# A change to a kernel

A Trainium2 kernel in raw Bass for eight cores. Each change is traced through the code before it is run; then its result is given, and at the end why.

## The inputs

From the reference program:

~~~python
kernel_name = 'mk_hybrid_d2_jaxref_1024_d737d4'
~~~

The reference program's inputs, by name, type and shape, before any split over the cores:

~~~text
L0_attn_a_x: float32 [8, 2048, 1024]
L0_attn_a_W_qkv: float32 [3072, 1024]
L0_attn_a_W_out: float32 [1024, 1024]
L0_attn_a_b_out: float32 [1024]
L0_attn_b_W_q: float32 [1024, 1024]
L0_attn_b_W_k: float32 [1024, 1024]
L0_attn_b_W_v: float32 [1024, 1024]
L0_attn_b_W_o: float32 [1024, 1024]
L0_attn_b_k_lod1: float32 [64, 2048]
L0_attn_b_v_lod1: float32 [64, 2048]
L0_attn_b_k_lod2: float32 [64, 2048]
L0_attn_b_v_lod2: float32 [64, 2048]
L0_ffn_w12: float32 [8, 2048, 1024]
L0_ffn_w3: float32 [8, 1024, 1024]
L0_ffn_shared_w1: float32 [4096, 1024]
L0_ffn_shared_w2: float32 [4096, 1024]
L0_ffn_shared_w3: float32 [1024, 4096]
L0_ffn_router_w: float32 [8, 1024]
L0_ffn_expert_bias: float32 [8]
L1_attn_a_W_DQ: float32 [1024, 32]
L1_attn_a_b_DQ: float32 [32]
L1_attn_a_W_UQ: float32 [32, 1024]
L1_attn_a_b_UQ: float32 [1024]
L1_attn_a_W_DKV: float32 [1024, 32]
L1_attn_a_b_DKV: float32 [32]
L1_attn_a_W_UK: float32 [32, 1024]
L1_attn_a_b_UK: float32 [1024]
L1_attn_a_W_UV: float32 [32, 1024]
L1_attn_a_b_UV: float32 [1024]
L1_attn_a_W_QR: float32 [32, 256]
L1_attn_a_b_QR: float32 [256]
L1_attn_a_W_KR: float32 [1024, 32]
L1_attn_a_b_KR: float32 [32]
L1_attn_a_W_O: float32 [1024, 1024]
L1_attn_a_b_O: float32 [1024]
L1_attn_b_Wq_w: float32 [1024, 1024]
L1_attn_b_Wq_b: float32 [1024]
L1_attn_b_Wk_w: float32 [1024, 1024]
L1_attn_b_Wk_b: float32 [1024]
L1_attn_b_Wv_w: float32 [1024, 1024]
L1_attn_b_Wv_b: float32 [1024]
L1_attn_b_Wo_w: float32 [1024, 1024]
L1_attn_b_Wo_b: float32 [1024]
L1_ffn_ln_gamma: float32 [1024]
L1_ffn_ln_beta: float32 [1024]
L1_ffn_mu: float32 [1024, 16, 16]
L1_ffn_scale: float32 [1]
L1_ffn_w1: float32 [16, 1024, 256]
L1_ffn_b1: float32 [16, 256]
L1_ffn_w2: float32 [16, 256, 1024]
L1_ffn_b2: float32 [16, 1024]
~~~

## The kernel

This version passes the check below. Parts that the changes do not touch are left out, as marked.

~~~python
# ... lines 1 to 6 stand in the diff
F32 = mybir.dt.float32
BF16 = mybir.dt.bfloat16
AF = mybir.ActivationFunctionType
ALU = mybir.AluOpType
AX = mybir.AxisListType
BF = ml_dtypes.bfloat16
D = 1024
N = 2048
NT = N // 128
DC = D // 128
NBIG = 80.0
BAND_OFF = 2048
STEP_OFF = 2432
ENGINES = ("tensor", "vector", "scalar", "gpsimd", "sync")
ALL_STEPS = ("l0a", "moe", "l0b", "moe", "l1a", "smoe", "l1b", "smoe")
def _f(a):
    return np.ascontiguousarray(np.asarray(a), dtype=np.float32)
def prep_weights(I):
    W = {}
    wqkv = np.asarray(I["L0_attn_a_W_qkv"])
    wr = wqkv.reshape(16, 3, 64, 1024)
    W["l0a_wqkvT"] = _f(np.concatenate([wr[:, 0].reshape(1024, 1024),
# ... lines 29 to 35 stand in the diff
    sw2 = np.asarray(I["L0_ffn_shared_w2"])
    sw3 = np.asarray(I["L0_ffn_shared_w3"])
    w12T = [np.ascontiguousarray(w12[e].T) for e in range(8)]
# ... lines 39 to 74 left out
    W["l1b_bq_col"] = _f(np.asarray(I["L1_attn_b_Wq_b"]).reshape(8, 128).T)
    W["l1b_wkT"] = _f(np.asarray(I["L1_attn_b_Wk_w"]).T)
    W["l1b_bk_col"] = _f(np.asarray(I["L1_attn_b_Wk_b"]).reshape(8, 128).T)
# ... lines 78 to 84 stand in the diff
    W["sm_scale"] = _f(np.asarray(I["L1_ffn_scale"]).reshape(1, 1))
    W["sm_w1"] = _f(I["L1_ffn_w1"])
    W["sm_b1"] = _f(np.asarray(I["L1_ffn_b1"]).reshape(16, 1, 256))
# ... lines 88 to 118 left out
    dqk = u - BAND_OFF - r
    W["mask_band"] = ((dqk >= 0) & (dqk <= 511)).astype(BF)
    u2 = np.arange(4992)[None, :]
# ... lines 122 to 160 stand in the diff
        return self._emit("vector", fn, "dve", wait)
    def s(self, fn, wait=None):
        return self._emit("scalar", fn, "act", wait)
    def g(self, fn, wait=None):
        return self._emit("gpsimd", fn, "gp", wait)
    def dma(self, fn, wait=None, q="sync", sem=None):
        return self._emit(q, fn, sem or ("Dsy" if q == "sync" else "Dgp"), wait)
    def dwait(self, tok, eng=None):
        s, cc = tok
        eng = eng or ("sync" if s == "Dsy" else "gpsimd")
        self._emit(eng, None, None, [tok])
    def mmgroup(self, entries):
        last = None
        nn = len(entries)
# ... lines 175 to 187 stand in the diff
        self.flush(self.blk)
    def flush(self, blk):
        for en in ENGINES:
            items = self.q[en]
            if not items:
# ... lines 193 to 207 stand in the diff
def _sbt(nc, name, shape, dt):
    _UNIQ[0] += 1
    return nc.sbuf_tensor(f"{name}_{_UNIQ[0]}", shape, dt)
def _pst(nc, name, shape, dt):
    _UNIQ[0] += 1
    return nc.psum_tensor(f"{name}_{_UNIQ[0]}", shape, dt)
def make_ctx(nc, es, p, W, io_names):
    c = Ctx()
    c.nc, c.es, c.p, c.W = nc, es, p, W
    c.hbm = {}
    for name, arr in W.items():
        dt = BF16 if arr.dtype == BF else F32
        c.hbm[name] = nc.dram_tensor(name, list(arr.shape), dt, kind="ExternalInput").ap()
    for name, shape, kind in io_names:
        c.hbm[name] = nc.dram_tensor(name, shape, F32, kind=kind).ap()
    sb = lambda nm, sh, dt=F32: es.enter_context(_sbt(nc, "S_" + nm, sh, dt))
    c.sb = sb
    c.xT = [sb(f"xT{i}", [128, N]) for i in range(DC)]
# ... lines 226 to 244 stand in the diff
def load_slab(c, hbm_name, dst_tiles, row0, nrows, col0, cols, idx0=None, dcol0=0):
    p = c.p
    tok = None
    for i in range(nrows // 128):
        src = c.hbm[hbm_name]
        if idx0 is not None:
            src = src[idx0]
        tok = p.dma(lambda e, i=i, src=src: e.dma_start(
            out=dst_tiles[i][:, dcol0:dcol0 + cols],
            in_=src[row0 + 128 * i:row0 + 128 * (i + 1), col0:col0 + cols]), q="gpsimd")
    return tok
def load_small(c, hbm_name, dst_ap):
    return c.p.dma(lambda e, dst_ap=dst_ap: e.dma_start(out=dst_ap, in_=c.hbm[hbm_name]))
def emit_ln2(c, src, out, gcol=None, bcol=None):
    p, nc = c.p, c.nc
    src_bf = (src is c.yT)
    with scope(c) as _oses:
        row2 = _oses.enter_context(_sbt(nc, "lnrow2", [1, 2048], F32))
        row3 = _oses.enter_context(_sbt(nc, "lnrow3", [1, 2048], F32))
        _emit_ln2_body(c, src, out, gcol, bcol, row2, row3)
def _emit_ln2_body(c, src, out, gcol, bcol, row2, row3):
    p, nc = c.p, c.nc
    src_bf = (src is c.yT)
    with scope(c) as ses:
        E = ses.enter_context
# ... lines 270 to 278 left out
        for i in range(DC):
            b = i % 2
            if src_bf:
                mt = src[i]
                cp = None
            else:
                mt = mirc[b]
                cp = p.s(lambda e, i=i, b=b: e.activation(mirc[b][:], src[i][:], AF.Copy),
# ... lines 287 to 290 left out
            for nb in range(4):
                sl = slice(512 * nb, 512 * (nb + 1))
                p.t(lambda e, mt=mt, sl=sl, i=i: e.matmul(
                    ps_sum[:, sl], c.ones_col_bf[:], mt[:, sl],
                    start=(i == 0), stop=(i == DC - 1)), wait=[cp])
                last = p.t(lambda e, b=b, sl=sl, i=i: e.matmul(
                    ps_sq[:, sl], c.ones_col_bf[:], sqc[b][:, sl],
                    start=(i == 0), stop=(i == DC - 1)), wait=[sq])
# ... lines 299 to 313 left out
    with scope(c) as ses:
        E = ses.enter_context
# ... lines 316 to 320 left out
        for row, dst in ((row2, repR), (row3, repMR)):
# ... lines 322 to 329 left out
        for i in range(DC):
            st = src[i]
            dv = p.v(lambda e, st=st: e.tensor_mul(tscr[:], st[:], repR[:]))
            if gcol is None:
                p.g(lambda e, i=i: e.tensor_sub(out[i][:], tscr[:], repMR[:]), wait=[dv])
                p.bar(("vector", "gpsimd"))
            else:
                gv = p.g(lambda e: e.tensor_sub(uscr[:], tscr[:], repMR[:]), wait=[dv])
                p.v(lambda e, i=i: e.tensor_scalar(out[i][:], uscr[:],
                                                   gcol[:, i:i + 1], bcol[:, i:i + 1],
# ... lines 340 to 354 stand in the diff
        E = ses.enter_context
        sqb = E(_sbt(nc, "nb_sq", [128, N], BF16))
        r1 = E(_sbt(nc, "nb_r1", [1, 2], F32))
        psn = E(_pst(nc, "nb_ps", [1, N], F32))
        pb = E(_pst(nc, "nb_pb", [128, 2], F32))
        lastmm = None
        for j, tiles in enumerate((qtiles, ktiles)):
            ntl = len(tiles)
            for t, tl in enumerate(tiles):
                pp = tl.shape[0]
                sq = p.s(lambda e, tl=tl, pp=pp: e.activation(sqb[0:pp, :], tl[:],
                                                              AF.Square), wait=[lastmm])
                for nb in range(4):
                    sl = slice(512 * nb, 512 * (nb + 1))
                    lastmm = p.t(lambda e, pp=pp, sl=sl, t=t, ntl=ntl: e.matmul(
                        psn[:, sl], c.ones_col_bf[0:pp, 0:1], sqb[0:pp, sl],
                        start=(t == 0), stop=(t == ntl - 1)), wait=[sq])
            p.bar(("tensor", "vector"))
            p.v(lambda e, j=j: e.tensor_reduce(r1[:, j:j + 1], psn[:], AX.X, ALU.max))
            p.bar(("tensor", "vector"))
        p.v(lambda e: e.tensor_mul(r1[:, 0:1], r1[:, 0:1], r1[:, 1:2]))
        p.bar(("vector", "scalar"))
        p.s(lambda e: e.activation(r1[:, 0:1], r1[:, 0:1], AF.Ln))
        p.bar(("vector", "scalar"))
        p.s(lambda e: e.activation(r1[:, 0:1], r1[:, 0:1], AF.Exp, scale=0.5))
        p.bar(("vector", "scalar"))
        p.v(lambda e: e.tensor_scalar(r1[:, 0:1], r1[:, 0:1], 2.0, None, ALU.add))
        p.bar(("vector",))
        p.v(lambda e: e.tensor_scalar(r1[:, 1:2], r1[:, 0:1], NBIG, None, ALU.add))
        p.bar(("tensor", "vector"))
        for j in range(2):
            p.t(lambda e, j=j: e.matmul(pb[:, j:j + 1], c.ones_row[0:1, 0:128],
                                        r1[:, j:j + 1], start=True, stop=True))
# ... lines 388 to 592 stand in the diff
        E = ses.enter_context
        gatesT = E(_sbt(nc, "mgT", [8, N], BF16))
        grep = E(_sbt(nc, "mgrep", [128, N], F32))
        xe = [E(_sbt(nc, f"mxe{i}", [128, N], BF16)) for i in range(DC)]
        wsl = [E(_sbt(nc, f"mw{i}", [128, 512], BF16)) for i in range(DC)]
# ... lines 598 to 608 left out
        tok = load_small(c, "sel8", sel8[:])
        tok = load_slab(c, "moe_routerT", rsl, 0, D, 0, 8)
        tok2 = load_small(c, "moe_ebias_row", erow[:])
        p.dwait(tok)
        p.dwait(tok2)
        p.barall()
        with scope(c) as rses:
            rps = rses.enter_context(_pst(nc, "mrp", [128, 8], F32))
# ... lines 617 to 648 left out
        for ex in range(12):
# ... lines 650 to 662 left out
            for i in range(DC):
                tokw3 = p.dma(lambda e, i=i, ex=ex: e.dma_start(
                    out=w3sl[i][:], in_=c.hbm["moe_w3T"][ex, 128 * i:128 * (i + 1), :]),
                    q="gpsimd", sem="Dgw")
            with scope(c) as ases:
# ... lines 668 to 676 left out
                for ch in range(9):
                    if ch < 8:
                        tok = None
                        for i in range(DC):
                            tok = p.dma(lambda e, i=i, ch=ch, ex=ex: e.dma_start(
# ... lines 682 to 684 left out
                                q="gpsimd", sem=("Dga" if ch % 2 == 0 else "Dgb"),
                                wait=([slab_rd.get(ch - 2)] if i == 0 else None))
# ... lines 687 to 691 left out
                    for nb in range(4):
# ... lines 693 to 707 left out
                        sv = p.s(lambda e, b=b: e.activation(silu[:], pa1[b][:],
                                                             AF.Silu),
                                 wait=[l1, a2rd.get(j - 1)])
# ... lines 711 to 744 left out
def emit_outproj(c, wo_name, ao, rows0, nrows, with_bias_row=None, add_y=False):
# ... lines 746 to 748 left out
        E = ses.enter_context
        wos = [E(_sbt(nc, f"opw{i}", [128, D], BF16)) for i in range(nch)]
        brow = E(_sbt(nc, "opbr", [1, D], F32))
        tok = None
# ... lines 753 to 761 left out
        pps = [E(_pst(nc, f"opp{i}", [128, 512], F32)) for i in range(2)]
        done = {}
# ... lines 764 to 784 left out
def emit_l0b(c):
    p, nc = c.p, c.nc
    SC = 1.0 / 8.0
    HG, gd = 4, 256
    with scope(c) as ses:
        E = ses.enter_context
# ... lines 791 to 794 left out
        ao = [E(_sbt(nc, f"bo{i}", [128, N], BF16)) for i in range(2)]
        va = [E(_sbt(nc, f"bv{i}", [128, HG * 65], BF16)) for i in range(NT)]
        pt = [E(_sbt(nc, f"bp{i}", [128, 512], BF16)) for i in range(2)]
        wsl = [E(_sbt(nc, f"bw{i}", [128, gd], BF16)) for i in range(DC)]
# ... lines 799 to 805 left out
        mstep = sin2
# ... lines 807 to 810 left out
        tok = load_small(c, "ebig2", eb2[:])
# ... lines 812 to 1055 left out
    src = c.hbm[hbm_name]
    if idx0 is not None:
        src = src[idx0]
    return c.p.dma(lambda e, src=src, dst_ap=dst_ap: e.dma_start(out=dst_ap, in_=src),
                   q="gpsimd")
def emit_l1a(c):
    p, nc = c.p, c.nc
    SC = float(1.0 / np.sqrt(160.0))
    HG = 2
    with scope(c) as ses:
        E = ses.enter_context
# ... lines 1067 to 1085 left out
        tok = load_cast(c, "l1a_wqr", wqr[0:32, :])
# ... lines 1087 to 1240 left out
def emit_smoe(c):
    p, nc = c.p, c.nc
    with scope(c) as ses:
        E = ses.enter_context
        gcol = E(_sbt(nc, "sgc", [128, 8], F32))
        bcol = E(_sbt(nc, "sbc", [128, 8], F32))
        sscal = E(_sbt(nc, "ssc", [1, 1], F32))
        tok = load_small(c, "sm_gamma_col", gcol[:])
        tok = load_small(c, "sm_beta_col", bcol[:])
        tok = load_small(c, "sm_scale", sscal[:])
        p.dwait(tok)
        p.barall()
        emit_ln2(c, c.yT, c.yT, gcol=gcol, bcol=bcol)
# ... lines 1254 to 1265 left out
        tok = load_slab(c, "sm_mu", musb, 0, D, 0, 256)
# ... lines 1267 to 1455 left out
        with scope(c) as eses:
# ... lines 1457 to 1467 left out
            for ex in range(16):
# ... lines 1469 to 1475 left out
                p.dwait(tok2)
# ... lines 1477 to 1522 left out
        with scope(c) as oses:
            pps = [oses.enter_context(_pst(nc, f"sop{i}", [128, 512], F32))
                   for i in range(2)]
            done = {}
            for j in range(DC * 4):
                dc, nb = j // 4, j % 4
# ... lines 1529 to 1536 left out
                done[j] = p.v(lambda e, dc=dc, sl=sl, b=b: e.tensor_add(
                    c.xT[dc][:, sl], c.xT[dc][:, sl], pps[b][:]), wait=[last])
        p.barall()
# ... lines 1540 to 1555 stand in the diff
    elif stp == "l0b":
        emit_ln2(c, c.xT, c.yT)
        emit_l0b(c)
    elif stp == "l1a":
        emit_ln2(c, c.xT, c.yT)
        emit_l1a(c)
    elif stp == "smoe":
# ... lines 1563 to 1570 stand in the diff
            c.p.v(lambda e, i=i: e.tensor_copy(c.xT[i][:], c.yT[i][:]))
        c.p.barall()
        c.p.seal()
    else:
        raise ValueError(stp)
def build_program(W, steps):
    nc = bass.Bass("TRN2", target_bir_lowering=False)
    with ExitStack() as es:
# ... lines 1579 to 1583 left out
        tok = None
# ... lines 1585 to 1587 left out
        p.dwait(tok)
        p.barall()
        p.seal()
        for stp in steps:
            emit_step(c, stp)
        tok = None
        for i in range(DC):
            tok = p.dma(lambda e, i=i: e.dma_start(
                out=c.hbm["xout"][128 * i:128 * (i + 1), :], in_=c.xT[i][:]),
                wait=[("dve", p.cnt.get("dve", 0)), ("act", p.cnt.get("act", 0))])
        p.dwait(tok)
        p.seal()
    return nc
def kernel(**inputs):
    _ = (inputs["L0_attn_b_v_lod1"], inputs["L0_attn_b_k_lod2"],
         inputs["L0_attn_b_v_lod2"])
    W = prep_weights(inputs)
# ... lines 1605 to 1615 left out
~~~

## The check

Each version is built for the chip and then run in the instruction-level simulator with its race detector on. The run must end, and the outputs must be finite and agree with the reference within bounds. A version can fail by a data race, a semaphore race, a deadlock, NaN or inf, wrong values, a read of memory that it has not written, or a refusal by the build. The simulator fills memory that was never written with NaN and refuses most reads of bytes that still belong to an earlier tile.

## Change 1, to the kernel above

~~~diff
--- before.py
+++ after.py
@@ -1,6 +1,6 @@
 import numpy as np
 import ml_dtypes
-from contextlib import ExitStack
+from contextlib import ExitStack, contextmanager
 import concourse.bass as bass
 import concourse.mybir as mybir
 from concourse.bass_utils import run_bass_kernel_spmd
@@ -29,7 +29,7 @@
                                         wr[:, 1].reshape(1024, 1024),
                                         wr[:, 2].reshape(1024, 1024)], 0).T)
     W["l0a_woutT"] = _f(np.asarray(I["L0_attn_a_W_out"]).T)
-    W["l0a_bout_row"] = _f(np.asarray(I["L0_attn_a_b_out"]).reshape(1, 1024))
+    W["l0a_bout_col"] = _f(np.asarray(I["L0_attn_a_b_out"]).reshape(8, 128).T)
     w12 = np.asarray(I["L0_ffn_w12"])
     w3 = np.asarray(I["L0_ffn_w3"])
     sw1 = np.asarray(I["L0_ffn_shared_w1"])
@@ -78,7 +78,7 @@
     W["l1b_wvT"] = _f(np.asarray(I["L1_attn_b_Wv_w"]).T)
     W["l1b_bv_row"] = _f(np.asarray(I["L1_attn_b_Wv_b"]).reshape(1, 1024))
     W["l1b_woT"] = _f(np.asarray(I["L1_attn_b_Wo_w"]).T)
-    W["l1b_bo_row"] = _f(np.asarray(I["L1_attn_b_Wo_b"]).reshape(1, 1024))
+    W["l1b_bo_col"] = _f(np.asarray(I["L1_attn_b_Wo_b"]).reshape(8, 128).T)
     W["sm_mu"] = _f(np.asarray(I["L1_ffn_mu"]).reshape(1024, 256))
     W["sm_gamma_col"] = _f(np.asarray(I["L1_ffn_ln_gamma"]).reshape(8, 128).T)
     W["sm_beta_col"] = _f(np.asarray(I["L1_ffn_ln_beta"]).reshape(8, 128).T)
@@ -122,39 +122,53 @@
     W["mask_step"] = ((u2 - STEP_OFF - r) >= 0).astype(BF)
     return W
 class P:
+    ENG = {"tensor": "pe", "vector": "dve", "scalar": "act", "gpsimd": "gp"}
+    CHAIN = {"vector": "dve", "scalar": "act", "gpsimd": "gp"}
     def __init__(self, nc, es):
         self.nc = nc
         self.es = es
         self.q = {e: [] for e in ENGINES}
         self.sems = {}
         self.cnt = {}
+        self.passed = {e: {} for e in ENGINES}
     def sem(self, name):
         if name not in self.sems:
             self.sems[name] = self.es.enter_context(self.nc.semaphore(name))
             self.cnt[name] = 0
         return self.sems[name]
-    CHAIN = {"vector": "dve", "scalar": "act", "gpsimd": "gp"}
+    def put(self, eng, fn, inc, wait):
+        w = []
+        for it in wait:
+            if it is None:
+                continue
+            self.sem(it[0])
+            if self.passed[eng].get(it[0], 0) >= it[1]:
+                continue
+            self.passed[eng][it[0]] = it[1]
+            w = [x for x in w if x[0] != it[0]] + [it]
+        tok = None
+        if inc:
+            self.sem(inc)
+            self.cnt[inc] += 16 if inc.startswith("D") else 1
+            tok = (inc, self.cnt[inc])
+        self.q[eng].append((fn, inc, w))
+        return tok
+    def mm(self, fn, wait=(), inc=True):
+        return self.put("tensor", fn, "pe" if inc else None, wait)
+    def ve(self, fn, wait=()):
+        return self.put("vector", fn, "dve", wait)
+    def sc(self, fn, wait=()):
+        return self.put("scalar", fn, "act", wait)
+    def po(self, fn, wait=()):
+        return self.put("gpsimd", fn, "gp", wait)
     def _emit(self, eng, fn, inc, wait):
         w = []
         ch = self.CHAIN.get(eng)
         if ch is not None and fn is not None and inc == ch:
             prev = self.cnt.get(ch, 0)
             if prev > 0:
-                self.sem(ch)
                 w.append((ch, prev))
-        for it in (wait or []):
-            if it is None:
-                continue
-            s, cc = it
-            self.sem(s)
-            w.append((s, cc))
-        newc = None
-        if inc:
-            self.sem(inc)
-            self.cnt[inc] += 16 if inc.startswith("D") else 1
-            newc = self.cnt[inc]
-        self.q[eng].append((fn, inc, w))
-        return (inc, newc) if inc else None
+        return self.put(eng, fn, inc, w + list(wait or []))
     def t(self, fn, wait=None):
         return self._emit("tensor", fn, "pe", wait)
     def v(self, fn, wait=None):
@@ -175,13 +189,17 @@
         for i, (fn, w) in enumerate(entries):
             last = self.t(lambda e, fn=fn, i=i: fn(e, i == 0, i == nn - 1), wait=w)
         return last
+    def group(self, fns, wait=()):
+        nn = len(fns)
+        tok = None
+        for i, fn in enumerate(fns):
+            tok = self.mm(lambda e, fn=fn, i=i: fn(e, i == 0, i == nn - 1),
+                          wait if i == 0 else (), inc=(i == nn - 1))
+        return tok
     def bar(self, engines=("tensor", "vector", "scalar", "gpsimd")):
-        waits = [(s, cc) for s, cc in self.cnt.items()
-                 if cc > 0 and not s.startswith("bar_")]
-        for s, _ in waits:
-            self.sem(s)
+        waits = [(s, cc) for s, cc in self.cnt.items() if cc > 0]
         for en in engines:
-            self.q[en].append((None, None, list(waits)))
+            self.put(en, None, None, waits)
     def barall(self):
         self.bar(ENGINES)
     def seal(self):
@@ -193,15 +211,26 @@
                 continue
             def runner(e, items=items):
                 for fn, inc, waits in items:
-                    for s, cc in waits:
+                    ahead = waits if fn is None else waits[:-1]
+                    for s, cc in ahead:
                         e.wait_ge(self.sems[s], cc)
-                    if fn is not None:
-                        ins = fn(e)
-                        if inc is not None:
-                            ins.then_inc(self.sems[inc],
-                                         16 if inc.startswith("D") else 1)
+                    if fn is None:
+                        continue
+                    ins = fn(e)
+                    if waits:
+                        ins._wait_ge(self.sems[waits[-1][0]], waits[-1][1])
+                    if inc is not None:
+                        ins.then_inc(self.sems[inc], 16 if inc.startswith("D") else 1)
             getattr(blk, en)(runner)
             self.q[en] = []
+@contextmanager
+def scope(c):
+    es = ExitStack()
+    try:
+        yield es
+    finally:
+        c.p.seal()
+        es.close()
 class Ctx:
     pass
 _UNIQ = [0]
@@ -226,19 +255,30 @@
     c.yT = [sb(f"yT{i}", [128, N], BF16) for i in range(DC)]
     c.ident = sb("ident", [128, 128], BF16)
     c.ones_col_bf = sb("ones_col_bf", [128, 1], BF16)
-    c.ones_row = sb("ones_row", [1, 2048])
     c.ones_row_bf = sb("ones_row_bf", [1, 128], BF16)
-    c.row1 = sb("row1", [1, 2048])
+    c.ones_bf = sb("ones_bf", [128, 128], BF16)
+    c.tri = sb("tri", [128, 128], BF16)
     c.negb = sb("negb", [128, 2])
-    c.srec = sb("srec", [128, 1024])
-    c.epscol = sb("epscol", [1, 1])
+    c.epscol = sb("epscol", [128, 1])
     return c
+@contextmanager
+def old_rows(c):
+    with scope(c) as es:
+        c.ones_row = es.enter_context(_sbt(c.nc, "ones_row", [1, 2048], F32))
+        c.row1 = es.enter_context(_sbt(c.nc, "row1", [1, 2048], F32))
+        c.srec = es.enter_context(_sbt(c.nc, "srec", [128, 1024], F32))
+        tok = c.p.dma(lambda e: e.dma_start(out=c.ones_row[:], in_=c.hbm["ones_row"]))
+        c.p.dwait(tok)
+        c.p.barall()
+        yield
 def load_consts(c):
     p = c.p
     p.v(lambda e: e.memset(c.epscol[:], 1e-5))
-    tok = None
+    p.v(lambda e: e.memset(c.ones_bf[:], 1.0))
+    tok = p.dma(lambda e: e.dma_start(
+        out=c.tri[:], in_=c.hbm["mask_step"][:, STEP_OFF:STEP_OFF + 128]))
     for nm, dst in (("ident_bf", c.ident), ("ones_col_bf", c.ones_col_bf),
-                    ("ones_row", c.ones_row), ("ones_row_bf", c.ones_row_bf)):
+                    ("ones_row_bf", c.ones_row_bf)):
         tok = p.dma(lambda e, nm=nm, dst=dst: e.dma_start(out=dst[:], in_=c.hbm[nm]))
     p.dwait(tok)
     p.barall()
@@ -340,15 +380,6 @@
                                                    ALU.mult, ALU.add), wait=[gv])
                 p.bar(("vector", "gpsimd", "scalar"))
     p.barall()
-from contextlib import contextmanager
-@contextmanager
-def scope(c):
-    es = ExitStack()
-    try:
-        yield es
-    finally:
-        c.p.seal()
-        es.close()
 def emit_negB(c, qtiles, ktiles, dh_total):
     p, nc = c.p, c.nc
     with scope(c) as ses:
@@ -388,205 +419,347 @@
         p.bar(("tensor", "vector"))
         p.v(lambda e: e.tensor_scalar_mul(c.negb[:], pb[:], -1.0))
     p.barall()
-def emit_attn_std(c, cfg):
+class Bank:
+    def __init__(self, ap):
+        self.ap = ap
+        self.free = []
+def ln_bufs(c, E):
+    L = Ctx()
+    L.xb = [E(_sbt(c.nc, f"nxb{i}", [128, 512], BF16)) for i in range(4)]
+    L.sq = [E(_sbt(c.nc, f"nsq{i}", [128, 512], BF16)) for i in range(4)]
+    L.xm = [E(_sbt(c.nc, f"nxm{i}", [128, 512], F32)) for i in range(3)]
+    L.mean = E(_sbt(c.nc, "nmean", [128, 512], F32))
+    L.msq = E(_sbt(c.nc, "nmsq", [128, 512], F32))
+    L.rs = E(_sbt(c.nc, "nrs", [128, 512], F32))
+    L.xbfree = [None] * 4
+    L.sqfree = [None] * 4
+    L.xmfree = [None] * 3
+    L.meanfree = None
+    L.msqfree = None
+    L.rsfree = None
+    L.k = 0
+    L.kx = 0
+    L.done = []
+    return L
+def ln_stats(c, L, nb, bsum, bsq, xtok):
+    p = c.p
+    sl = slice(512 * nb, 512 * (nb + 1))
+    for i in range(DC):
+        r = L.k % 4
+        L.k += 1
+        cb = p.ve(lambda e, r=r, i=i: e.tensor_copy(L.xb[r][:], c.xT[i][:, sl]),
+                  [xtok, L.xbfree[r]])
+        sq = p.sc(lambda e, r=r, i=i: e.activation(L.sq[r][:], c.xT[i][:, sl], AF.Square),
+                  [xtok, L.sqfree[r]])
+        L.xbfree[r] = p.mm(lambda e, r=r, i=i: e.matmul(
+            bsum.ap, c.ones_bf[:], L.xb[r][:], start=(i == 0), stop=(i == DC - 1)),
+            [cb] + (bsum.free if i == 0 else []))
+        L.sqfree[r] = p.mm(lambda e, r=r, i=i: e.matmul(
+            bsq.ap, c.ones_bf[:], L.sq[r][:], start=(i == 0), stop=(i == DC - 1)),
+            [sq] + (bsq.free if i == 0 else []))
+        last = (L.xbfree[r], L.sqfree[r])
+    mean = p.ve(lambda e: e.tensor_scalar_mul(L.mean[:], bsum.ap, 1.0 / 1024.0),
+                [last[0], L.meanfree])
+    msq = p.sc(lambda e: e.activation(L.msq[:], L.mean[:], AF.Square), [mean, L.msqfree])
+    var = p.ve(lambda e: e.scalar_tensor_tensor(L.rs[:], bsq.ap, 1.0 / 1024.0, L.msq[:],
+                                                ALU.mult, ALU.subtract),
+               [last[1], msq, L.rsfree])
+    L.msqfree = var
+    bsum.free = [mean]
+    bsq.free = [var]
+    ln = p.sc(lambda e: e.activation(L.rs[:], L.rs[:], AF.Ln, bias=c.epscol[:, 0:1]), [var])
+    rs = p.sc(lambda e: e.activation(L.rs[:], L.rs[:], AF.Exp, scale=-0.5), [ln])
+    return mean, rs
+def ln_norm(c, L, nb, stats, ytok):
+    p = c.p
+    mean, rs = stats
+    sl = slice(512 * nb, 512 * (nb + 1))
+    for i in range(DC):
+        r = L.kx % 3
+        L.kx += 1
+        sb = p.po(lambda e, r=r, i=i: e.tensor_sub(L.xm[r][:], c.xT[i][:, sl], L.mean[:]),
+                  [mean, L.xmfree[r]])
+        y = p.ve(lambda e, r=r, i=i: e.tensor_mul(c.yT[i][:, sl], L.xm[r][:], L.rs[:]),
+                 [sb, rs])
+        L.xmfree[r] = y
+        ytok.append(y)
+    L.meanfree = sb
+    L.rsfree = y
+    L.done = [sb, y, rs]
+def load_wide(c, name, dst, col0, cols, sem, wait=()):
+    src = c.hbm[name].rearrange("(i p) c -> p i c", p=128)
+    tok = None
+    for h in range(2):
+        tok = c.p.put("gpsimd", lambda e, h=h: e.dma_start(
+            out=dst[:, 4 * h:4 * h + 4, :], in_=src[:, 4 * h:4 * h + 4, col0:col0 + cols]),
+            sem, wait)
+    return tok
+def emit_attn(c, cfg):
     p, nc = c.p, c.nc
-    nh = cfg["nh"]
-    HG, gd = 4, 256
+    causal = cfg["causal"]
+    scale = cfg["scale"]
     with scope(c) as ses:
         E = ses.enter_context
-        qa = [E(_sbt(nc, f"aq{i}", [128, N], BF16)) for i in range(2)]
-        ka = [E(_sbt(nc, f"ak{i}", [128, N], BF16)) for i in range(2)]
-        ao = [E(_sbt(nc, f"ao{i}", [128, N], BF16)) for i in range(2)]
-        va = [E(_sbt(nc, f"avv{i}", [128, HG * 65], BF16)) for i in range(NT)]
-        pt = [E(_sbt(nc, f"apt{i}", [128, 512], BF16)) for i in range(2)]
-        wsl = [E(_sbt(nc, f"awr{i}", [128, gd], BF16)) for i in range(DC)]
-        wos = [E(_sbt(nc, f"awo{i}", [128, D], BF16)) for i in range(2)]
-        brow = E(_sbt(nc, "abrow", [1, D], F32))
-        bvrow = E(_sbt(nc, "abvrow", [1, D], F32))
-        bqcol = E(_sbt(nc, "abqcol", [128, 8], F32))
-        bkcol = E(_sbt(nc, "abkcol", [128, 8], F32))
-        mstep = E(_sbt(nc, "amstep", [128, 4992], BF16)) if cfg["causal"] else None
-        tok = None
-        if cfg["causal"]:
-            tok = load_small(c, "mask_step", mstep[:])
-        if cfg.get("bout_row"):
-            tok = load_small(c, cfg["bout_row"], brow[:])
-        if cfg.get("bv_row"):
-            tok = load_small(c, cfg["bv_row"], bvrow[:])
-        if cfg.get("bq_col"):
-            tok = load_small(c, cfg["bq_col"], bqcol[:])
-            tok = load_small(c, cfg["bk_col"], bkcol[:])
-        if tok is not None:
-            p.dwait(tok)
-        for i in range(NT):
-            p.v(lambda e, i=i: e.memset(
-                va[i][:].rearrange("p (h x) -> p h x", x=65)[:, :, 64:65], 1.0))
-        p.barall()
-        for g in range(nh // HG):
-            for kind in ("q", "k"):
-                dst = qa if kind == "q" else ka
-                sc = cfg["scale"] if kind == "q" else 1.0
-                bcol = None
-                if cfg.get("b" + kind + "_col"):
-                    bcol = bqcol if kind == "q" else bkcol
-                tok = load_slab(c, cfg["w" + kind], wsl, 0, D,
-                                cfg[kind + "off"] + gd * g, gd)
-                p.dwait(tok)
-                p.barall()
-                with scope(c) as ps_es:
-                    pps = [ps_es.enter_context(_pst(nc, f"aqp{i}", [128, 512], F32))
-                           for i in range(2)]
-                    done = {}
-                    for j in range(2 * 4):
-                        oc, nb = j // 4, j % 4
-                        b = j % 2
+        vt = E(_sbt(nc, "avt", [128, NT, 1024], BF16))
+        kt_ = [E(_sbt(nc, f"akt{i}", [128, N], BF16)) for i in range(2)]
+        wqk = [[E(_sbt(nc, f"awqk{i}{j}", [128, DC, 128], BF16)) for j in range(2)]
+               for i in range(2)]
+        wvo = E(_sbt(nc, "awvo", [128, DC, 1024], BF16))
+        bcols = E(_sbt(nc, "abc", [128, 24], F32))
+        nb_sq = E(_sbt(nc, "anbs", [128, 512], BF16))
+        nb_mx = E(_sbt(nc, "anbm", [128, 8], F32))
+        nb_t = E(_sbt(nc, "anbt", [128, 8], F32))
+        nbias = [E(_sbt(nc, f"anb{i}", [128, 1], F32)) for i in range(2)]
+        qa = [E(_sbt(nc, f"aqa{i}", [128, N], BF16)) for i in range(4)]
+        ps = E(_pst(nc, "aps", [128, 8 * 512], F32))
+        bank = [Bank(ps[:, 512 * i:512 * (i + 1)]) for i in range(8)]
+        wv_t = []
+        for h in range(2):
+            wv_t.append(p.put("gpsimd", lambda e, h=h: e.dma_start(
+                out=wvo[:, :, 512 * h:512 * h + 512],
+                in_=c.hbm[cfg["wv"]].rearrange("(i p) c -> p i c", p=128)[
+                    :, :, cfg["voff"] + 512 * h:cfg["voff"] + 512 * h + 512]),
+                f"Dwv{h}", ()))
+        w_t = {}
+        def load_qk(pr, wait=()):
+            w_t[pr] = [load_wide(c, cfg["w" + k], wqk[pr % 2][j], cfg[k + "off"] + 128 * pr,
+                                 128, f"Dw{k}{pr % 2}", wait) for j, k in enumerate("qk")]
+        load_qk(0)
+        load_qk(1)
+        b_t = []
+        for j, nm in enumerate(("bq_col", "bk_col", "bout_col")):
+            if cfg.get(nm):
+                b_t.append(p.dma(lambda e, j=j, nm=nm: e.dma_start(
+                    out=bcols[:, 8 * j:8 * j + 8], in_=c.hbm[cfg[nm]])))
+        b_t = b_t[-1:]
+        bv = [None, ()]
+        ytok = {}
+        v_t = {}
+        qk_t = {}
+        rot = [0]
+        proj_banks = [bank[i] for i in (0, 1, 2, 3)]
+        def nxt(banks):
+            rot[0] += 1
+            return banks[rot[0] % len(banks)]
+        def v_tile(nt, b, h):
+            yt = ytok[nt // 4]
+            tok = p.group([lambda e, st, sp, i=i: e.matmul(
+                b.ap, c.yT[i][:, 128 * nt:128 * (nt + 1)],
+                wvo[:, i, 512 * h:512 * h + 512], start=st, stop=sp) for i in range(DC)],
+                b.free + [yt[-1], wv_t[h]])
+            dst = vt[:, nt, 512 * h:512 * h + 512]
+            if bv[0] is None:
+                ev = p.ve(lambda e: e.tensor_copy(dst, b.ap), [tok])
+            else:
+                ev = p.ve(lambda e: e.tensor_tensor(
+                    dst, b.ap, bv[0][:, 512 * h:512 * h + 512], ALU.add), [tok, bv[1]])
+            b.free = [ev]
+            v_t[nt] = ev
+            return tok
+        def qk_block(pr, j, nb, b, wait=()):
+            sl = slice(512 * nb, 512 * (nb + 1))
+            w = wqk[pr % 2][j]
+            for i in range(DC):
+                tok = p.mm(lambda e, i=i: e.matmul(
+                    b.ap, w[:, i, :], c.yT[i][:, sl], start=(i == 0), stop=(i == DC - 1)),
+                    b.free + [ytok[nb][-1], w_t[pr][j]] if i == 0 else (), inc=(i == DC - 1))
+                if i < DC - 1:
+                    yield
+            dst = qa[pr] if j == 0 else kt_[pr % 2]
+            s = scale if j == 0 else 1.0
+            if cfg.get("bq_col"):
+                ev = p.ve(lambda e: e.tensor_scalar(
+                    dst[:, sl], b.ap, bcols[:, 8 * j + pr:8 * j + pr + 1], s,
+                    ALU.add, ALU.mult), [tok] + b_t + list(wait))
+            else:
+                ev = p.ve(lambda e: e.tensor_scalar_mul(dst[:, sl], b.ap, s),
+                          [tok] + list(wait))
+            b.free = [ev]
+            qk_t[(pr, j, nb)] = ev
+            qk_t[(pr, "mm")] = tok
+            yield
+        nb_free = [None]
+        nb_tok = {}
+        exp_last = {}
+        def norm_bound(pr, banks):
+            mx = []
+            for j in range(2):
+                for nb in range(4):
+                    sl = slice(512 * nb, 512 * (nb + 1))
+                    src = qa[pr] if j == 0 else kt_[pr % 2]
+                    sq = p.ve(lambda e, src=src, sl=sl: e.tensor_mul(
+                        nb_sq[:], src[:, sl], src[:, sl]), [qk_t[(pr, j, nb)], nb_free[0]])
+                    b = nxt(banks)
+                    nb_free[0] = p.mm(lambda e, b=b: e.matmul(
+                        b.ap, c.ones_bf[:], nb_sq[:], start=True, stop=True), b.free + [sq])
+                    m = p.ve(lambda e, b=b, col=4 * j + nb: e.tensor_reduce(
+                        nb_mx[:, col:col + 1], b.ap, AX.X, ALU.max), [nb_free[0]])
+                    b.free = [m]
+                    yield
+            m1 = p.ve(lambda e: e.tensor_reduce(nb_t[:, 0:1], nb_mx[:, 0:4], AX.X, ALU.max), [m])
+            m2 = p.ve(lambda e: e.tensor_reduce(nb_t[:, 1:2], nb_mx[:, 4:8], AX.X, ALU.max), [m])
+            m3 = p.ve(lambda e: e.tensor_mul(nb_t[:, 2:3], nb_t[:, 0:1], nb_t[:, 1:2]), [m2])
+            l1 = p.sc(lambda e: e.activation(nb_t[:, 3:4], nb_t[:, 2:3], AF.Ln), [m3])
+            l2 = p.sc(lambda e: e.activation(nb_t[:, 4:5], nb_t[:, 3:4], AF.Exp, scale=0.5),
+                      [l1])
+            nb_tok[pr] = p.ve(lambda e: e.tensor_scalar(
+                nbias[pr % 2][:], nb_t[:, 4:5], -1.0, -2.0, ALU.mult, ALU.add),
+                [l2, exp_last.get(pr - 2)])
+            yield
+        with scope(c) as les:
+            L = ln_bufs(c, les.enter_context)
+            if cfg.get("bv_row"):
+                bv[0] = les.enter_context(_sbt(nc, "abv", [128, 1024], F32))
+                bv[1] = p.dma(lambda e: e.dma_start(
+                    out=bv[0][:], in_=c.hbm[cfg["bv_row"]].broadcast_to([128, 1024])))
+            st = {}
+            for nb in range(5):
+                if nb < 4:
+                    st[nb] = ln_stats(c, L, nb, bank[4 + 2 * (nb % 2)], bank[5 + 2 * (nb % 2)],
+                                      None)
+                    ytok[nb] = []
+                    ln_norm(c, L, nb, st[nb], ytok[nb])
+                if nb > 0:
+                    for nt in range(4 * nb - 4, 4 * nb):
+                        for h in range(2):
+                            tok = v_tile(nt, nxt(proj_banks), h)
+                    for j in range(2):
+                        for _ in qk_block(0, j, nb - 1, nxt(proj_banks)):
+                            pass
+            if cfg["add_y"]:
+                for nb in range(4):
+                    for i in range(DC):
                         sl = slice(512 * nb, 512 * (nb + 1))
-                        ents = []
-                        for i in range(DC):
-                            ents.append((
-                                lambda e, st, sp, i=i, oc=oc, sl=sl, b=b: e.matmul(
-                                    pps[b][:], wsl[i][:, 128 * oc:128 * (oc + 1)],
-                                    c.yT[i][:, sl], start=st, stop=sp),
-                                [done.get(j - 2)] if i == 0 else None))
-                        last = p.mmgroup(ents)
-                        colj = (2 * g + oc)
-                        if bcol is not None:
-                            done[j] = p.v(lambda e, oc=oc, sl=sl, b=b, colj=colj, dst=dst,
-                                          sc=sc, bcol=bcol: e.tensor_scalar(
-                                dst[oc][:, sl], pps[b][:], bcol[:, colj:colj + 1], sc,
-                                ALU.add, ALU.mult), wait=[last])
-                        else:
-                            done[j] = p.s(lambda e, oc=oc, sl=sl, b=b, dst=dst,
-                                          sc=sc: e.activation(
-                                dst[oc][:, sl], pps[b][:], AF.Copy, scale=sc), wait=[last])
-                p.barall()
-            tok = load_slab(c, cfg["wv"], wsl, 0, D, cfg["voff"] + gd * g, gd)
-            p.dwait(tok)
-            p.barall()
-            with scope(c) as vses:
-                vps = [vses.enter_context(_pst(nc, f"avp{i}", [128, 256], F32))
-                       for i in range(2)]
-                vdone = {}
-                for nt in range(NT):
-                    b = nt % 2
-                    ents = []
-                    for i in range(DC):
-                        ents.append((
-                            lambda e, st, sp, i=i, nt=nt, b=b: e.matmul(
-                                vps[b][:], c.yT[i][:, 128 * nt:128 * (nt + 1)],
-                                wsl[i][:, 0:256], start=st, stop=sp),
-                            [vdone.get(nt - 2)] if i == 0 else None))
-                    if cfg.get("bv_row"):
-                        ents.append((
-                            lambda e, st, sp, b=b, g=g: e.matmul(
-                                vps[b][:], c.ones_row[0:1, 0:128],
-                                bvrow[0:1, gd * g:gd * (g + 1)], start=st, stop=sp), None))
-                    last = p.mmgroup(ents)
-                    vdone[nt] = p.v(lambda e, nt=nt, b=b: e.tensor_copy(
-                        va[nt][:].rearrange("p (h x) -> p h x", x=65)[:, :, 0:64],
-                        vps[b][:].rearrange("p (h x) -> p h x", x=64)), wait=[last])
-            p.barall()
-            emit_negB(c, qa, ka, 64)
-            with scope(c) as hses:
-                sps = [hses.enter_context(_pst(nc, f"asp{i}", [128, 512], F32))
-                       for i in range(2)]
-                opsq = [hses.enter_context(_pst(nc, f"aop{i}", [65, 512], F32))
-                        for i in range(2)]
-                rpsq = [hses.enter_context(_pst(nc, f"arp{i}", [64, 512], F32))
-                        for i in range(2)]
-                expd = {}
-                mld = {}
-                rpd = {}
-                cpd2 = {}
-                for hh in range(HG):
-                    ti, ro = (hh * 64) // 128, (hh * 64) % 128
-                    for qb in range(4):
-                        jq = hh * 4 + qb
-                        o = jq % 2
-                        ops = opsq[o]
-                        rps = rpsq[o]
-                        qsl = slice(512 * qb, 512 * (qb + 1))
-                        kts = [kt for kt in range(NT)
-                               if (not cfg["causal"]) or 128 * kt <= 512 * qb + 511]
-                        avd = {}
-                        for idx, kt in enumerate(kts):
-                            b = idx % 2
-                            mm = p.t(lambda e, kt=kt, b=b, ti=ti, ro=ro, qsl=qsl: e.matmul(
-                                sps[b][:], ka[ti][ro:ro + 64, 128 * kt:128 * (kt + 1)],
-                                qa[ti][ro:ro + 64, qsl], start=True, stop=True),
-                                wait=[expd.get(idx - 2)])
-                            ex = p.s(lambda e, b=b: e.activation(
-                                pt[b][:], sps[b][:], AF.Exp, bias=c.negb[:, 0:1]),
-                                wait=[mm, avd.get(idx - 2)])
-                            expd[idx] = ex
-                            wv = [ex]
-                            if cfg["causal"] and 128 * kt + 127 > 512 * qb:
-                                u0 = STEP_OFF + 512 * qb - 128 * kt
-                                dv = p.v(lambda e, b=b, u0=u0: e.tensor_mul(
-                                    pt[b][:], pt[b][:], mstep[:, u0:u0 + 512]), wait=[ex])
-                                expd[idx] = dv
-                                wv = [dv]
-                            av = p.t(lambda e, kt=kt, b=b, hh=hh, idx=idx, ops=ops,
-                                     nn=len(kts):
-                                     e.matmul(ops[:], va[kt][:, 65 * hh:65 * hh + 65],
-                                              pt[b][:], start=(idx == 0),
-                                              stop=(idx == nn - 1)),
-                                     wait=(wv + [mld.get(jq - 2)] if idx == 0 else wv))
-                            avd[idx] = av
-                        expd = {-2: expd.get(len(kts) - 2), -1: expd.get(len(kts) - 1)}
-                        rc = p.v(lambda e, ops=ops, o=o: e.reciprocal(
-                            c.row1[0:1, 512 * o:512 * o + 512], ops[64:65, :]),
-                                 wait=[avd[len(kts) - 1], rpd.get(jq - 2)])
-                        rp = p.t(lambda e, rps=rps, o=o: e.matmul(
-                            rps[:], c.ones_row[0:1, 0:64],
-                            c.row1[0:1, 512 * o:512 * o + 512],
-                            start=True, stop=True),
-                                 wait=[rc, cpd2.get(jq - 2)])
-                        rpd[jq] = rp
-                        cp = p.v(lambda e, rps=rps, o=o: e.tensor_copy(
-                            c.srec[0:64, 512 * o:512 * o + 512], rps[:]),
-                                 wait=[rp, mld.get(jq - 2)])
-                        cpd2[jq] = cp
-                        mld[jq] = p.v(lambda e, ti=ti, ro=ro, qsl=qsl, ops=ops, o=o:
-                                      e.tensor_mul(ao[ti][ro:ro + 64, qsl], ops[0:64, :],
-                                                   c.srec[0:64, 512 * o:512 * o + 512]),
-                                      wait=[cp])
-            p.barall()
-            tok = None
-            for i in range(2):
-                tok = p.dma(lambda e, i=i, g=g: e.dma_start(
-                    out=wos[i][:], in_=c.hbm[cfg["wo"]][gd * g + 128 * i:
-                                                        gd * g + 128 * (i + 1), :]),
-                    q="gpsimd")
-            p.dwait(tok)
-            p.barall()
-            with scope(c) as oses:
-                pps = [oses.enter_context(_pst(nc, f"apo{i}", [128, 512], F32))
-                       for i in range(2)]
-                done = {}
-                for j in range(DC * 4):
-                    oc, nb = j // 4, j % 4
-                    b = j % 2
-                    sl = slice(512 * nb, 512 * (nb + 1))
-                    ents = []
-                    for i in range(2):
-                        ents.append((
-                            lambda e, st, sp, i=i, oc=oc, sl=sl, b=b: e.matmul(
-                                pps[b][:], wos[i][:, 128 * oc:128 * (oc + 1)],
-                                ao[i][:, sl], start=st, stop=sp),
-                            [done.get(j - 2)] if i == 0 else None))
-                    if g == 0 and cfg.get("bout_row"):
-                        ents.append((lambda e, st, sp, oc=oc, b=b: e.matmul(
-                            pps[b][:], brow[0:1, 128 * oc:128 * (oc + 1)],
-                            c.ones_row[0:1, 0:512], start=st, stop=sp), None))
-                    if g == 0 and cfg.get("add_y"):
-                        ents.append((lambda e, st, sp, oc=oc, sl=sl, b=b: e.matmul(
-                            pps[b][:], c.ident[:], c.yT[oc][:, sl], start=st, stop=sp),
-                            None))
-                    last = p.mmgroup(ents)
-                    done[j] = p.v(lambda e, oc=oc, sl=sl, b=b: e.tensor_add(
-                        c.xT[oc][:, sl], c.xT[oc][:, sl], pps[b][:]), wait=[last])
-            p.barall()
+                        L.done.append(p.po(lambda e, i=i, sl=sl: e.tensor_add(
+                            c.xT[i][:, sl], c.xT[i][:, sl], c.yT[i][:, sl]),
+                            [ytok[nb][i]]))
+            ln_done = list(L.done) + [v_t[15]]
+            wv_last = tok
+        xadd = L.done[-1:] if cfg["add_y"] else []
+        pt = [E(_sbt(nc, f"apt{i}", [128, 2, 512], BF16)) for i in range(3)]
+        o_sb = E(_sbt(nc, "aosb", [128, 512], F32))
+        s_sb = E(_sbt(nc, "assb", [128, 512], F32))
+        qa += [E(_sbt(nc, f"aqb{i}", [128, N], BF16)) for i in range(4)]
+        sps = [ps[:, 1024 * i:1024 * (i + 1)].rearrange("p (h x) -> p h x", h=2)
+               for i in range(2)]
+        s_free = [bank[0].free + bank[1].free, bank[2].free + bank[3].free]
+        ob, sb_ = bank[4], bank[5]
+        fb = [bank[6], bank[7]]
+        for _ in norm_bound(0, fb):
+            pass
+        wo_t = p.put("gpsimd", lambda e: e.dma_start(
+            out=wvo[:, 0:4, :], in_=c.hbm[cfg["wo"]].rearrange("(i p) c -> p i c", p=128)[:, 0:4, :]),
+            "Dwo", [wv_last])
+        wo_t = p.put("gpsimd", lambda e: e.dma_start(
+            out=wvo[:, 4:8, :], in_=c.hbm[cfg["wo"]].rearrange("(i p) c -> p i c", p=128)[:, 4:8, :]),
+            "Dwo", [wv_last])
+        ao_t = {}
+        def outproj(qb):
+            sl = slice(512 * qb, 512 * (qb + 1))
+            for oc in range(DC):
+                b = nxt(fb)
+                for i in range(DC):
+                    tok = p.mm(lambda e, i=i, oc=oc, b=b: e.matmul(
+                        b.ap, wvo[:, i, 128 * oc:128 * (oc + 1)], qa[i][:, sl],
+                        start=(i == 0), stop=(i == DC - 1)),
+                        b.free + [ao_t[(7, qb)], wo_t] if i == 0 else (), inc=(i == DC - 1))
+                    if i < DC - 1:
+                        yield
+                b.free = [p.ve(lambda e, oc=oc, b=b: e.scalar_tensor_tensor(
+                    c.xT[oc][:, sl], b.ap, bcols[:, 16 + oc:17 + oc], c.xT[oc][:, sl],
+                    ALU.add, ALU.add), [tok] + b_t + xadd)]
+                yield
+        def next_pair(pr, kfree):
+            for j in range(2):
+                for nb in range(4):
+                    yield from qk_block(pr, j, nb, nxt(fb),
+                                        ln_done + ([kfree] if j == 1 else []))
+            if pr + 1 < 8:
+                load_qk(pr + 1, [qk_t[(pr - 1, "mm")]])
+            yield from norm_bound(pr, fb)
+        steps = []
+        for pr in range(8):
+            for qb in range(4):
+                kts = list(range(4 * qb + 4)) if causal else list(range(NT))
+                for idx, kt in enumerate(kts):
+                    steps.append((pr, qb, kt, idx == 0, idx == len(kts) - 1))
+        per_pair = len(steps) // 8
+        fill = []
+        def run_fill(n):
+            while n > 0 and fill:
+                try:
+                    next(fill[0])
+                    n -= 1
+                except StopIteration:
+                    fill.pop(0)
+        exps = {}
+        avs = {}
+        s_last = {}
+        fin = [None, None]
+        def lo(qb, kt):
+            return max(0, 128 * (kt - 4 * qb)) if causal else 0
+        def av_step(t):
+            pr, qb, kt, first, last = steps[t]
+            q0 = lo(qb, kt)
+            pb = pt[t % 3]
+            w = [exps[t], v_t[15]] + (ob.free if first else [])
+            for h in range(2):
+                col = 128 * pr + 64 * h
+                p.mm(lambda e, h=h, col=col: e.matmul(
+                    ob.ap[64 * h:64 * h + 64, q0:512], vt[:, kt, col:col + 64],
+                    pb[:, h, q0:512], start=first, stop=last), w, inc=False)
+                w = ()
+            w = sb_.free if first else ()
+            for h in range(2):
+                tok = p.mm(lambda e, h=h: e.matmul(
+                    sb_.ap[64 * h:64 * h + 64, q0:512], c.ones_bf[:, 0:64],
+                    pb[:, h, q0:512], start=first, stop=last), w, inc=(h == 1))
+                w = ()
+            avs[t] = tok
+            if last:
+                sl = slice(512 * qb, 512 * (qb + 1))
+                c1 = p.ve(lambda e: e.tensor_copy(o_sb[:], ob.ap), [tok, fin[0]] + ln_done)
+                c2 = p.ve(lambda e: e.tensor_copy(s_sb[:], sb_.ap), [tok])
+                ob.free, sb_.free = [c1], [c2]
+                rc = p.ve(lambda e: e.reciprocal(s_sb[:], s_sb[:]), [c2])
+                fin[0] = ao_t[(pr, qb)] = p.ve(lambda e: e.tensor_mul(
+                    qa[pr][:, sl], o_sb[:], s_sb[:]), [rc])
+                if pr == 7:
+                    fill.append(outproj(qb))
+        def score_step(t):
+            pr, qb, kt, first, last = steps[t]
+            if t % per_pair == 0 and pr < 7:
+                fill.append(next_pair(pr + 1, s_last.get(pr - 1)))
+            q0 = lo(qb, kt)
+            sb2 = sps[t % 2]
+            w = s_free[t % 2] + [qk_t[(pr, 0, qb)], qk_t[(pr, 1, kt // 4)]]
+            for h in range(2):
+                ro = 64 * h
+                tok = p.mm(lambda e, h=h, ro=ro: e.matmul(
+                    sb2[:, h, q0:512], kt_[pr % 2][ro:ro + 64, 128 * kt:128 * (kt + 1)],
+                    qa[pr][ro:ro + 64, 512 * qb + q0:512 * (qb + 1)],
+                    start=True, stop=True), w, inc=(h == 1))
+                w = ()
+            s_last[pr] = tok
+            pb = pt[t % 3]
+            ex = p.sc(lambda e: e.activation(
+                pb[:, :, q0:512], sb2[:, :, q0:512], AF.Exp, bias=nbias[pr % 2][:, 0:1]),
+                [tok, nb_tok[pr], avs.get(t - 3)] + ln_done)
+            s_free[t % 2] = [ex]
+            exp_last[pr] = ex
+            if causal and kt >= 4 * qb:
+                ex = p.ve(lambda e: e.tensor_mul(
+                    pb[:, :, q0:q0 + 128], pb[:, :, q0:q0 + 128],
+                    c.tri[:].unsqueeze(1).broadcast_to([128, 2, 128])), [ex])
+            exps[t] = ex
+        for t in range(len(steps)):
+            score_step(t)
+            run_fill(2 if steps[t][0] < 7 else 3)
+            if t > 0:
+                av_step(t - 1)
+        av_step(len(steps) - 1)
+        run_fill(10 ** 6)
+        p.barall()
 def emit_moe(c):
     p, nc = c.p, c.nc
     with scope(c) as ses:
@@ -1540,16 +1713,24 @@
 L0A_CFG = dict(nh=16, scale=1.0 / 32.0, causal=False,
                wq="l0a_wqkvT", wk="l0a_wqkvT", wv="l0a_wqkvT",
                qoff=0, koff=1024, voff=2048,
-               wo="l0a_woutT", bout_row="l0a_bout_row", add_y=True)
+               wo="l0a_woutT", bout_col="l0a_bout_col", add_y=True)
 L1B_CFG = dict(nh=16, scale=1.0 / 32.0, causal=True,
                wq="l1b_wqT", wk="l1b_wkT", wv="l1b_wvT",
                qoff=0, koff=0, voff=0,
                bq_col="l1b_bq_col", bk_col="l1b_bk_col", bv_row="l1b_bv_row",
-               wo="l1b_woT", bout_row="l1b_bo_row", add_y=False)
+               wo="l1b_woT", bout_col="l1b_bo_col", add_y=False)
 def emit_step(c, stp):
     if stp == "l0a":
-        emit_ln2(c, c.xT, c.yT)
-        emit_attn_std(c, L0A_CFG)
+        emit_attn(c, L0A_CFG)
+        return
+    if stp == "l1b":
+        emit_attn(c, L1B_CFG)
+        return
+    with old_rows(c):
+        emit_old(c, stp)
+def emit_old(c, stp):
+    if stp == "l0a":
+        emit_attn(c, L0A_CFG)
     elif stp == "moe":
         emit_ln2(c, c.xT, c.yT)
         emit_moe(c)
@@ -1563,8 +1744,7 @@
         emit_ln2(c, c.xT, c.yT)
         emit_smoe(c)
     elif stp == "l1b":
-        emit_ln2(c, c.xT, c.yT)
-        emit_attn_std(c, L1B_CFG)
+        emit_attn(c, L1B_CFG)
     elif stp == "lntest":
         emit_ln2(c, c.xT, c.yT)
         for i in range(DC):
~~~

### Trace

1. Hunks in order.
- Imports: `contextmanager` moves to the top.
- Weights: `l0a_bout_col` and `l1b_bo_col`, [128,8], replace the rows.
- `P`: `put` drops a wait its engine has passed; `mm/ve/sc/po` have no self-chain; `group` increments only on its last matmul; `bar` uses `put`.
- Runner: the last wait is attached with `_wait_ge`.
- Constants: `ones_bf`, `tri`, `epscol` [128,1]; `ones_row`, `row1`, `srec` move to `old_rows`.
- `scope` moves up.
- `emit_attn_std` becomes `ln_bufs`, `ln_stats`, `ln_norm`, `load_wide`, `emit_attn`: one 8-bank PSUM tensor, semaphores `Dwv0/1`, `Dwq0/1`, `Dwk0/1`, `Dwo`.
- Configs and dispatch: l0a and l1b skip `old_rows`.

2. `put`. Is a dropped wait safe? `passed[eng]` rises only when a wait enters that engine's queue, and within one instruction the larger value replaces the smaller. Later compute stands behind it; the Trainium skill gives ScalarE and VectorE queues as strict FIFO. Even if GpSimd DMAs could overtake a wait attached to compute, the attention's DMAs wait on `pe` tokens, while its `po` calls wait only on `dve`. No drop matters there.

3. `group` and `inc=False`. A token stands for earlier uncounted matmuls. The Trainium skill's tensor engine page says matmuls start and complete in program order, so `inc=(h == 1)` covers h=0. It closes.

4. Constants. `tri` comes from `mask_step[:, 2432:2560]`, that is j >= r: key on partition, query on column. It and `ones_bf` are written before `barall`. `old_rows` loads `ones_row` before yielding. `epscol` is now wider; its use in `_emit_ln2_body` lies in omitted lines. If that use is `c.epscol[:]` beside a [1,2048] row, partition counts would differ; this stays open.

5. Space, in bytes. Persistent: 65536 + 32768 + 256 + 2 + 256 + 256 + 256 + 8 + 4 = 99342. Attention: `vt` 32768, `kt_` 8192, `wqk` 8192, `wvo` 16384, `bcols` 96, `nb_sq` 1024, `nb_mx`/`nb_t` 64, `nbias` 8, `qa` 16384 = 83112. Second phase: `pt` 6144, `o_sb`/`s_sb` 4096, four more `qa` 16384 = 26624. Total 209078 against about 208 KiB, taken as 212992; padding of a few small tensors fits in the roughly 3914 left. The LN phase adds 4096+4096+6144+6144+4096 = 24576, less. PSUM is exactly 16384.

6. `ln_stats`/`ln_norm`. nb=0 uses banks 4,5, nb=1 banks 6,7, nb=2 banks 4,5 again after `bsum.free=[mean]`, `bsq.free=[var]`. Does the new `mean` overwrite data ScalarE still squares? The prior `var` waited for `msq` on VectorE, and `meanfree` covers GpSimd. `rs` waits `rsfree`, the last `y`. `xm` slot reuse waits for its `y`. Closed.

7. add_y. `tensor_add` writes xT after `ytok[nb][i]`. That `y` waited on `sb` (the GpSimd read) and `rs` (after all ScalarE squares), and follows the VectorE copies. `outproj` waits `xadd`, the last add. Closed.

8. DMA counts. In l1b three `bcols` loads and the bias broadcast share `Dsy`. Can `b_t`, the third count, be met by the fourth DMA? The first VectorE user is `v_tile` with `[tok, bv[1]]`, the full total; `b_t` is then dropped as passed. In l0a there is one load. `Dwq0` goes to 32 for pair 0; pair 2's load waits `qk_t[(0,"mm")]`, whose matmul follows the PE waits for both weight halves. No race.

9. Memory of `les`. `pt` is written by `exp` with `ln_done`, `o_sb` by `c1` with `ln_done`, `s_sb` by `c2` behind `c1`, `qa[4]` onward through `wait=ln_done`. `v_t[15]` comes after the last read of `abv`; `rs`, `y`, `sb` follow the stats readers, the PE ones through `var`. `wvo` is overwritten by `wo` only after `wv_last`. Closed.

10. Projections and fill. One `qk_block` yields 7+1 times; eight give 64, `norm_bound` 9, total 73. Causal pairs have 4+8+12+16 = 40 steps, 80 fill turns; the full ones 64 steps, 128 turns. So `nb_tok[pr+1]` exists before its score; no KeyError. `kt_` slot reuse waits `s_last[pr-1]`, `nbias` reuse waits `exp_last.get(pr - 2)`, both final by then.

11. Scores. t=0 writes banks 0,1 after `bank.free`; t=1 banks 2,3; t=2 banks 0,1 after exp 0. The two row tiles (partitions 0-63 and 64-127) go to different banks, as the skill's tiling warning demands. `pt[t%3]` waits `avs[t-3]`, set because `av_step(t-1)` precedes score t+1.

12. AV. Is a column read without a write? For qb=0, kt=0 has q0=0 and start=True over 512 columns; kt=3 adds only 384:512. qb=1 starts with kt=0 at q0=0. The h=0 start clears quadrants 0-1, h=1 quadrants 2-3, so neither erases the other. `tri` multiplies exactly the diagonal 128 columns. `c1`, `c2` wait `tok` and free each bank before reuse.

13. In-place output. `tensor_mul` writes `qa[pr][:, sl]`. Does any score still need that q? All scores of (pr,qb) precede the last AV matmul, which `c1` and `c2` awaited; score t+1 reads other columns. For pair 7, `outproj` waits `ao_t[(7, qb)]`, the newest VectorE count among all pairs for that block.

14. Values. Pair pr uses columns 128*pr for q, k, v and wo rows 128*i, matching `qa[i]`. `-bound-2` uses squared norms over both heads of the pair, so it bounds each head and is tighter than the old sum over two tiles. `(psum + bias) + xT` adds the bias once. Closures bind arguments or per-call locals, so deferred lambdas hold their values.

15. Operands. `scalar_tensor_tensor` has one PSUM tensor input and one SBUF input; GpSimd touches only SBUF; casts are GpSimd DMAs. Output at partition 64 with M=64 is a legal column tile. `_wait_ge` on returned instructions and `broadcast_to` depend on the builder.

16. Weighing. No ordering, count or space fault follows from printed lines. The riskiest new access is reuse of the normalization scratch without a barrier, closed by `[tok, nb_tok[pr], avs.get(t - 3)] + ln_done`. What remains is the unseen use of `epscol` and builder acceptance. The forecast is a pass.

Verdict before the run: it passes the check (chance of passing: 70 in 100).

### Result

The version passed the check. It also gave the right result on a Trainium2 chip.

## Why change 1 passed

A near version was refused by the build:

~~~text
AssertionError: ran out of SBUF while allocating tensor aqb3_874 (dt.bfloat16[128, 2048]); need 4096B, have 3616B (base=225728, top=229344)
  line 1786, in kernel: nc = build_program(W, list(ALL_STEPS))
  line 1772, in build_program: emit_step(c, stp)
  line 1727, in emit_step: emit_attn(c, L1B_CFG)
  line 642, in emit_attn: qa += [E(_sbt(nc, f"aqb{i}", [128, N], BF16)) for i in range(4)]
~~~

From that version to this one (the hunks that bear on the fault; one other is left out):

~~~diff
--- before.py
+++ after.py
@@ -508,5 +507,4 @@
         wvo = E(_sbt(nc, "awvo", [128, DC, 1024], BF16))
         bcols = E(_sbt(nc, "abc", [128, 24], F32))
-        bvrep = E(_sbt(nc, "abv", [128, 1024], F32)) if cfg.get("bv_row") else None
         nb_sq = E(_sbt(nc, "anbs", [128, 512], BF16))
         nb_mx = E(_sbt(nc, "anbm", [128, 8], F32))
@@ -534,8 +532,6 @@
                 b_t.append(p.dma(lambda e, j=j, nm=nm: e.dma_start(
                     out=bcols[:, 8 * j:8 * j + 8], in_=c.hbm[cfg[nm]])))
-        if bvrep is not None:
-            b_t.append(p.dma(lambda e: e.dma_start(
-                out=bvrep[:], in_=c.hbm[cfg["bv_row"]].broadcast_to([128, 1024]))))
         b_t = b_t[-1:]
+        bv = [None, ()]
         ytok = {}
         v_t = {}
@@ -553,9 +549,9 @@
                 b.free + [yt[-1], wv_t[h]])
             dst = vt[:, nt, 512 * h:512 * h + 512]
-            if bvrep is None:
+            if bv[0] is None:
                 ev = p.ve(lambda e: e.tensor_copy(dst, b.ap), [tok])
             else:
                 ev = p.ve(lambda e: e.tensor_tensor(
-                    dst, b.ap, bvrep[:, 512 * h:512 * h + 512], ALU.add), [tok] + b_t)
+                    dst, b.ap, bv[0][:, 512 * h:512 * h + 512], ALU.add), [tok, bv[1]])
             b.free = [ev]
             v_t[nt] = ev
@@ -613,4 +609,8 @@
         with scope(c) as les:
             L = ln_bufs(c, les.enter_context)
+            if cfg.get("bv_row"):
+                bv[0] = les.enter_context(_sbt(nc, "abv", [128, 1024], F32))
+                bv[1] = p.dma(lambda e: e.dma_start(
+                    out=bv[0][:], in_=c.hbm[cfg["bv_row"]].broadcast_to([128, 1024])))
             st = {}
             for nb in range(5):
@@ -634,7 +634,7 @@
                             c.xT[i][:, sl], c.xT[i][:, sl], c.yT[i][:, sl]),
                             [ytok[nb][i]]))
-            ln_done = list(L.done)
+            ln_done = list(L.done) + [v_t[15]]
             wv_last = tok
-        xadd = ln_done[-1:] if cfg["add_y"] else []
+        xadd = L.done[-1:] if cfg["add_y"] else []
         pt = [E(_sbt(nc, f"apt{i}", [128, 2, 512], BF16)) for i in range(3)]
         o_sb = E(_sbt(nc, "aosb", [128, 512], F32))
~~~

The tightest place is SBUF when `qa += [E(_sbt(nc, f"aqb{i}", [128, N], BF16)) for i in range(4)]` runs. The near version held `bvrep` in the long-lived scope: 1024 fp32 values, 4096 bytes per partition. Its last tile, `aqb3`, then met base 225728 under top 229344. It needed 4096 and had 3616, so it was 480 bytes short. Only `L1B_CFG` has `bv_row`, which is why the refusal names that call and not l0a.

Here the row is `bv[0] = les.enter_context(...)`, and it closes with the normalization scratch before `pt`, `o_sb`, `s_sb` and the last four `qa` tiles are allocated. `aqb3` starts 4096 bytes lower and ends at 225728, leaving 3616. In the first phase scratch plus row take 24576, less than the 26624 that follow.

The early release needs an order for the reused bytes. `ln_done = list(L.done) + [v_t[15]]` lists the last add that reads the bias ahead of the first writers of the later tiles; `put` drops that entry because their engines have already waited for a later `dve` count, which gives the same order. `bv[1]` orders its load before the first read. The deciding rule, that simultaneously open allocations must fit, comes from the message and the code.

The trace in hindsight. The forecast was right. Step 5 decided it: 99342 + 83112 + 26624 = 209078 recounts correctly. The 3914 bytes it left under 212992 agree with the 3616 that remain under the message's top; the printed top is 32 below 229376, and the other 266 are probably padding and small reserved tensors, which the message does not itemise. Step 9 closed the matching reuse of the scratch. Step 4's doubt about `epscol` and step 15's doubts about `_wait_ge` and `broadcast_to` rested on left-out lines or the builder; the pass settles them. Step 5 did not know the padding and assumed that it fits, which the message confirms.

To carry over. When a change enlarges long-lived SBUF tiles to near the limit, add up each phase in bytes for every configuration, optional bias tiles included. For a tile moved into a shorter scope, check that its last reader is in the wait list of the tiles that take its bytes, or is covered by a wait that their first writers already stand behind.
